# A change to a kernel

A Trainium2 kernel in raw Bass. Each change is traced through the code before it is run; then its result is given, and at the end why.

## The inputs

From the reference program:

~~~python
kernel_name = 'mk_cond_seq_d2_seqx_r2_f2e8d7'
~~~

The reference program's inputs, by name, type and shape:

~~~text
x: float32 [64, 128, 512]
cond_2048: float32 [64, 1024]
mask_BxS_ik0: int32 [64, 128]
L0_cond_ln_g: float32 [512]
L0_cond_ln_b: float32 [512]
L0_cond_ada_w: float32 [1536, 1024]
L0_cond_ada_b: float32 [1536]
L0_cond_in_proj_w: float32 [2048, 512]
L0_cond_conv_w: float32 [1024, 4]
L0_cond_conv_b: float32 [1024]
L0_cond_x_proj_w: float32 [96, 1024]
L0_cond_dt_proj_w: float32 [1024, 64]
L0_cond_dt_proj_b: float32 [1024]
L0_cond_A_log: float32 [1024, 16]
L0_cond_D_param: float32 [1024]
L0_cond_out_proj_w: float32 [512, 1024]
L1_cond_norm_scale: float32 [512]
L1_cond_norm_bias: float32 [512]
L1_cond_Wq: float32 [512, 512]
L1_cond_bq: float32 [512]
L1_cond_Wk: float32 [512, 512]
L1_cond_bk: float32 [512]
L1_cond_Wv: float32 [512, 512]
L1_cond_bv: float32 [512]
L1_cond_film_emb_W: float32 [1024, 1024]
L1_cond_film_emb_b: float32 [1024]
L1_cond_film_norm_scale: float32 [512]
L1_cond_film_norm_bias: float32 [512]
L1_cond_film_out_W: float32 [512, 512]
L1_cond_film_out_b: float32 [512]
~~~

## The kernel

This version passes the check below. Parts that the changes do not touch are left out, as marked.

~~~python
from contextlib import ExitStack
import concourse.bass as bass
from concourse import mybir
F32 = mybir.dt.float32
I32 = mybir.dt.int32
ALU = mybir.AluOpType
ACT = mybir.ActivationFunctionType
AX = mybir.AxisListType
P = 128
D = 512
DI = 1024
NST = 16
# ... lines 13 to 18 left out
KI = DI // P
GB = 2
GT = GB * P
UNITS = NST * 4
XD = RANK + 2 * NST
def wait(eng, sem, value):
    if isinstance(value, int) and value <= 0:
        return
    eng.wait_ge(sem, value)
# ... lines 28 to 72 stand in the diff
    def sem(name):
        return ctx.enter_context(nc.semaphore(name))
    x_in = sb("x_in", [P, GB, D])
    stats = sb("stats", [P, GB, 6])
    mv = sb("mv", [P, GB, 2])
    lnv = sb("lnv", [P, GB])
    rstd = sb("rstd", [P, GB])
    nmr = sb("nmr", [P, GB])
    xnF = [sb(f"xnF{i}", [P, KD, GT]) for i in range(2)]
    xin = [sb(f"xin{i}", [P, 2, GB, TAPS - 1 + P]) for i in range(2)]
    u = [sb(f"u{i}", [P, KI, GT]) for i in range(2)]
    tmp = [sb(f"tmp{i}", [P, D]) for i in range(2)]
    xd = sb("xd", [XD + 1, GT])
    dt = [sb(f"dt{i}", [P, 2, GT]) for i in range(2)]
# ... lines 87 to 119 stand in the diff
        return 0 <= at + d < NG
    def side_at(at):
        return [(kind, j, d, slots) for kind, j, d, slots in SIDE if inside(at, d)]
    def sigs_at(at):
        return [(kind, j, d) for kind, j, d, _ in side_at(at) if kind in SIGS]
# ... lines 125 to 141 stand in the diff
        with eng.Fori(0, (NG - 4) // 2) as i:
            body(i * 2 + 1, 1)
            body(i * 2 + 2, 2)
        for at in range(NG - 3, NG + 1):
            body(at, at)
    block = ctx.enter_context(nc.Block())
    @block.sync
    def _(sp):
        def load_b(sp, g, k):
# ... lines 151 to 158 stand in the diff
            n = gq * GB + b
            sp_wait(sp, x1_done, n)
            sp.dma_start(gb[:, :], io["gate"][bass.ds(n, 1), :].rearrange("b d -> (b d)").partition_broadcast(P)).then_inc(gate_loaded, 16)
            sp_wait(sp, x1_stored, n * 16)
            sp.dma_start(xres[:, :], io["x"][bass.ds(n, 1), :, :].rearrange("b t d -> (b t) d")).then_inc(xres_loaded, 16)
        def keep(sp, gq, b):
            n = gq * GB + b
            sp_wait(sp, x1_done, n + 1)
            sp.dma_start(io["x1"][bass.ds(n, 1), :, :].rearrange("b t d -> (b t) d"), xres[:, :]).then_inc(x1_stored, 16)
        def body(g, at):
            ge, gp, gq = g + 2, g + 1, g - 1
            if inside(at, 2):
                sp_wait(sp, filled["XN"], ge * 2)
# ... lines 172 to 178 left out
            if inside(at, 1):
                sp_wait(sp, xd_done, gp + 1)
                for k in range(4):
                    sp_wait(sp, b_loaded[k], 16 * gp)
                    sp_wait(sp, c_loaded[k], 16 * gp)
                sp.dma_start(io["b"], xd[RANK:XD, :]).then_inc(b_stored, 16)
                sp_wait(sp, b_stored, 16 * gp + 16)
                load_b(sp, gp, 0)
                load_b(sp, gp, 1)
                load_c(sp, gp, 0)
                load_b(sp, gp, 2)
                load_c(sp, gp, 1)
                load_b(sp, gp, 3)
                load_c(sp, gp, 2)
        over_groups(sp, body)
# ... lines 194 to 223 stand in the diff
                    last = pe.transpose(out[:, s:s + P], yz[:, b, k * P:(k + 1) * P], C["ident"][:, :])
            last.then_inc(yt_done, 1)
        def piece(kind, j, out, part, own, par):
            half, two = part // 2, (2 * (part % 2), 2 * (part % 2) + 1)
            if kind == "Z":
                b, hf = Z_BLOCK[j]
                last = pe.matmul(out[:, :], xnF[par][:, part, b * P:(b + 1) * P],
                                 W["in"][:, part, DI + hf * D:DI + (hf + 1) * D], start=(part == 0), stop=(part == KD - 1))
# ... lines 232 to 238 stand in the diff
                    for b in range(GB):
                        s, k = (e * GB + b) * P, 2 * j + e
                        last = pe.transpose(out[:, s:s + P], x_in[:, b, k * P:(k + 1) * P], C["ident"][:, :])
            elif kind == "XI":
                if part == 0:
                    wait(pe, xn_done, own * 2 + 2)
                e = 2 * j + half
                for k in two:
                    last = pe.matmul(out[:, half * GT:(half + 1) * GT], W["in"][:, k, e * P:(e + 1) * P],
                                     xnF[par][:, k, :], start=(k == 0), stop=(k == KD - 1))
            elif kind == "CV":
                if part == 0:
                    wait(pe, xin_done, own * 4 + (j + 1))
                e = 2 * j + half
                for t in two:
                    last = pe.matmul(out[:, half * GT:(half + 1) * GT].rearrange("p (b t) -> p b t", b=GB),
                                     W["conv"][:, e, t, :], xin[j % 2][:, half, :, t:t + P], start=(t == 0), stop=(t == TAPS - 1))
            elif kind == "XP":
                if part == 0:
                    wait(pe, u_done, own * 4 + 4)
                for k in (2 * part, 2 * part + 1):
                    last = pe.matmul(out[0:XD, 0:GT], W["x"][:, k, 0:XD], u[par][:, k, :], start=(k == 0), stop=(k == KI - 1))
            elif kind == "DT":
                wait(pe, xd_done, own + 1)
                for i in range(2):
                    e = 2 * j + i
                    last = pe.matmul(out[:, i * GT:(i + 1) * GT], W["dt"][:, e * P:(e + 1) * P], xd[:, :], start=True, stop=True)
            if part == PARTS[kind] - 1:
                last.then_inc(filled[kind], 1)
# ... lines 268 to 294 stand in the diff
    def _(act):
        act.preload_act_table_set("natural_log_exp_and_others")
# ... lines 297 to 304 stand in the diff
            wait(act, filled[kind], nth(kind, j, own))
            if kind == "XN":
                for part in range(2):
                    for b in range(GB):
                        k, s = 2 * j + part, (part * GB + b) * P
                        last = act.activation(xnF[par][:, k, b * P:(b + 1) * P], src[:, s:s + P], ACT.Identity,
                                              scale=C["gm0"][:, bass.ds(own * GB + b, 1), k], bias=C["bm0"][:, bass.ds(own * GB + b, 1), k])
                last.then_inc(xn_done, 1)
            elif kind == "XI":
                wait(act, filled["CV"], own * 4 + (j - 1))
                act.activation(xin[j % 2][:, :, :, TAPS - 1:].rearrange("p e b t -> p (e b) t"),
                               src[:, :].rearrange("p (e b t) -> p (e b) t", e=2, b=GB), ACT.Copy).then_inc(xin_done, 1)
            elif kind == "XP":
                wait(act, b_stored, 16 * own)
                act.activation(xd[0:XD, :], src[0:XD, 0:GT], ACT.Copy).then_inc(xd_done, 1)
        def staged(kind, j, stage, src, t, own, old):
            if stage == 0:
                wait(act, filled[kind], nth(kind, j, own))
                if old:
                    wait(act, EMPTIED[old[0]], nth(*old))
                if kind == "Z":
                    act.activation(t[:, :], src[:, :], ACT.Exp, scale=-1.0).then_inc(step0[kind], 1)
                elif kind == "CV":
                    for e in range(2):
                        last = act.activation(t[:, e * GT:(e + 1) * GT], src[:, e * GT:(e + 1) * GT], ACT.Exp, scale=-1.0,
                                              bias=C["ncb"][:, 2 * j + e:2 * j + e + 1])
                    last.then_inc(step0[kind], 1)
                else:
                    act.activation(t[:, :], src[:, :], ACT.Abs).then_inc(step0[kind], 1)
            elif stage == 1:
                wait(act, step0[kind], nth(kind, j, own))
                if kind == "DT":
                    act.activation(t[:, :], t[:, :], ACT.Exp, scale=-1.0).then_inc(step1[kind], 1)
                else:
                    act.activation(t[:, :], t[:, :], ACT.Ln, bias=1.0).then_inc(step1[kind], 1)
            else:
                wait(act, step1[kind], nth(kind, j, own))
                if kind == "DT":
# ... lines 343 to 357 stand in the diff
            late = [(e, at - 1, g - 1) for e in (work(at - 1, UNITS) if at > FIRST else [])]
            side = late + [(e, at, g) for e in work(at, 0)]
# ... lines 360 to 389 stand in the diff
                        act.activation(x_in[:, b, :], x_in[:, b, :], ACT.Identity, scale=rstd[:, b:b + 1],
                                       bias=nmr[:, b:b + 1]).then_inc(xhat_done, 1)
        over_groups(act, body)
# ... lines 393 to 416 stand in the diff
            else:
                wait(dve, filled[kind], nth(kind, j, own))
            if kind == "Z":
                b, hf = Z_BLOCK[j]
                wait(dve, yz_done, own * 4 + 2 * hf)
                dve.tensor_tensor(zs[:, b, :], src[:, :], t[:, :], ALU.mult).then_inc(zs_done, 1)
            elif kind == "O":
                wait(dve, gate_loaded, own * 32 + 16 * (j + 1))
                dve.tensor_tensor(gb[:, :], src[:, :], gb[:, :], ALU.mult).then_inc(og_done, 1)
            elif kind == "CV":
                wait(dve, dmm_done, own * 4 - 8 + (j + 1))
                wait(dve, filled["XP"], own - 1)
                for e in range(2):
                    last = dve.scalar_tensor_tensor(u[par][:, 2 * j + e, :], src[:, e * GT:(e + 1) * GT],
                                                    C["cb"][:, 2 * j + e:2 * j + e + 1], t[:, e * GT:(e + 1) * GT],
# ... lines 432 to 473 stand in the diff
                        dve.bn_stats(stats[:, b, :], x_in[:, b, :]).then_inc(bn_done, 1)
                if inside(at, 2) and q == Q_AGGR:
# ... lines 476 to 484 stand in the diff
        over_groups(dve, body)
    @block.gpsimd
    def _(gps):
        def scale_b(g, p):
            j, n = p // 8, 2 * (p % 8)
            wait(gps, scan_done, g * UNITS + 2 * (p - B_RING + 1))
            if p < 8 and p % 2 == 0:
                wait(gps, b_loaded[p // 2], 16 * g + 16)
            if p % 8 == 0:
# ... lines 494 to 515 stand in the diff
                        gps.tensor_tensor(xres[:, :], xres[:, :], gb[:, :], ALU.add).then_inc(x1_done, 1)
        over_groups(gps, body)
def attention(nc, ctx, NG, C, io):
    def sb(name, shape, dt=F32):
        return ctx.enter_context(nc.sbuf_tensor("p3_" + name, shape, dt))
    def sem(name):
        return ctx.enter_context(nc.semaphore(name))
# ... lines 523 to 530 left out
    mv = sb("mv1", [P, GB, 2])
    rstd = sb("rstd1", [P, 2, GB])
# ... lines 533 to 545 left out
    at = sb("at", [P, GB, KD, P])
# ... lines 547 to 560 left out
    s = {n: sem("p3_" + n) for n in names}
    f = {n: sem("p3_filled_" + n) for n in ("XN", "K", "V", "Q", "ET", "QT", "AT", "Y", "HT", "F")}
# ... lines 563 to 573 left out
    def _(sp):
# ... lines 575 to 582 left out
        def body(g, S, A, B, Cc):
            sg, a, c = g + 2, g + 1, g - 1
            if S:
                sp_wait(sp, s["ln1_done"], sg * GB)
# ... lines 587 to 589 left out
            if A:
                sp_wait(sp, s["mask_done"], a)
                sp.dma_start(mask_i[:, :].rearrange("p (b t) -> p b t", b=GB),
                             io["mask"][bass.ds(a * GB, GB), :].partition_broadcast(P)).then_inc(s["mask_loaded"], 16)
            if Cc:
                sp_wait(sp, s["out_stored"], c * 16)
                sp.dma_start(xr[:, :, :], io["x1"][bass.ds(c * GB, GB), :, :].rearrange("b t d -> t b d")).then_inc(s["xr_loaded"], 16)
                sp_wait(sp, s["f_done"], c * GB + GB)
# ... lines 598 to 601 left out
    def _(pe):
        ident = C["ident"][:, :]
# ... lines 604 to 611 left out
        def body(g, S, A, B, Cc):
# ... lines 613 to 620 left out
            if A:
                for j in range(2):
# ... lines 623 to 628 left out
                    last.then_inc(f["XN"], 1)
# ... lines 630 to 645 left out
            if A:
                if isinstance(g, int) and g == -1:
                    pe.wait_ge(s["w_in"], 16 * 11)
                for j in range(2):
                    wait(pe, s["xn_done"], a * 2 + 2)
# ... lines 651 to 691 left out
    def _(act):
        act.preload_act_table_set("natural_log_exp_and_others")
        def body(g, S, A, B, Cc):
# ... lines 695 to 699 left out
            if A:
                if isinstance(g, int) and g == -1:
                    act.wait_ge(s["w_in"], 16 * 11)
                for j in range(2):
                    wait(act, f["XN"], a * 2 + (j + 1))
                    wait(act, f["Q"], a * 2)
                    for e in range(2):
                        k = 2 * j + e
                        last = act.activation(xnF[:, k, :], banks[1][j][:, e * GT:(e + 1) * GT], ACT.Identity,
                                              scale=cols[:, 0, k:k + 1], bias=cols[:, 1, k:k + 1])
# ... lines 710 to 752 left out
    def _(dve):
        def by_head(t):
            return t.rearrange("p (h e) -> p h e", e=HD)
        def body(g, S, A, B, Cc):
# ... lines 757 to 853 left out
            def sum_queries(b):
                wait(dve, s["qe_done"], a * 2 + (b + 1))
                dve.tensor_reduce(qsum[:, b, :], by_head(q[:, b, :]), AX.X, ALU.add).then_inc(s["qsum_r"], 1)
# ... lines 857 to 864 left out
    def _(gps):
        gps.wait_ge(s["w_in"], 16 * 11)
        def body(g, S, A, B, Cc):
            a, c = g + 1, g - 1
            if Cc:
                wait(gps, s["xr_loaded"], c * 16 + 16)
                for b in range(GB):
                    gps.tensor_tensor(xr[:, b, :], xr[:, b, :], bo[:, :], ALU.add).then_inc(s["xb_done"], 1)
                for b in range(GB):
                    wait(gps, s["hsig_done"], c * 2 + (b + 1))
                    wait(gps, f["F"], c * 2 + (b - 1))
                    gps.tensor_tensor(hF[:, b, :], hp[:, b, :], ht[:, b, :], ALU.mult).then_inc(s["hF_done"], 1)
            if A:
                for j in range(2):
                    wait(gps, s["rk_done"], a + 1)
                    blk = k_e[:, 2 * j:2 * j + 2, :].rearrange("p k (b t) -> p (k b) t", b=GB)
                    r = ksum[:, 2 * j:2 * j + 2, :].rearrange("p k b -> p (k b)").unsqueeze(2).broadcast_to([P, 4, P])
                    gps.tensor_tensor(blk, blk, r, ALU.mult).then_inc(s["es_done"], 1)
                for b in range(GB):
                    wait(gps, s["qmax_done"], a * 2 + (b + 1))
                    blk = q[:, b, :].rearrange("p (h e) -> p h e", e=HD)
                    gps.tensor_tensor(blk, blk, qmax[:, b, :].unsqueeze(2).broadcast_to([P, NH, HD]), ALU.subtract).then_inc(s["qsub_done"], 1)
        over_groups(gps, body)
def setup(nc, ctx, NB, W, C, io):
    def sb(name, shape, dt=F32):
        return ctx.enter_context(nc.sbuf_tensor(name, shape, dt))
    def sem(name):
        return ctx.enter_context(nc.semaphore(name))
# ... lines 893 to 905 left out
    cond_in, early_in, cols_in, gbias_in, weights_in, gate_out = (
        sem(n) for n in ("cond_in", "early_in", "cols_in", "gbias_in", "weights_in", "gate_out"))
    mats_in = [sem(f"mats_in{k}") for k in range(KC)]
    cleared, mod_copied, mod_turned = (sem(n) for n in ("cleared", "mod_copied", "mod_turned"))
    silu_e, silu_v, mod_done, mod_v, gate_v, a_exp = (sem(n) for n in ("silu_e", "silu_v", "mod_done", "mod_v", "gate_v", "a_exp"))
# ... lines 911 to 913 left out
    def _(sp):
# ... lines 915 to 917 left out
        sp.dma_start(C["ident"][:, :], io["ident"]).then_inc(early_in, 16)
        sp.dma_start(C["cw"][:, :, :], io["conv_w"]).then_inc(early_in, 16)
# ... lines 920 to 925 left out
        sp.dma_start(C["cb"][:, :], io["conv_b"]).then_inc(weights_in, 16)
        sp.dma_start(C["A"][:, :, :], io["A_log"].rearrange("(k p) n -> p k n", p=P)).then_inc(weights_in, 16)
        sp.dma_start(C["dcol"][:, :], io["D"]).then_inc(weights_in, 16)
        sp.dma_start(W["dt"][0:RANK, :], io["dtT"]).then_inc(weights_in, 16)
        sp.dma_start(W["dt"][XD:XD + 1, :], io["dt_b"]).then_inc(weights_in, 16)
        sp.dma_start(W["x"][:, :, :], io["xT"].rearrange("(k p) n -> p k n", p=P)).then_inc(weights_in, 16)
        for k in range(KD):
            sp.dma_start(W["in"][:, k, :], io["inT"].rearrange("(k p) n -> p k n", p=P)[:, k, :]).then_inc(weights_in, 16)
        sp.dma_start(W["out"][:, :, :], io["outT"].rearrange("(k p) n -> p k n", p=P)).then_inc(weights_in, 16)
# ... lines 935 to 939 left out
    def _(act):
        act.preload_act_table_set("natural_log_exp_and_others")
        act.wait_ge(cond_in, 16)
        act.activation(ec[:, :, :], cT[:, :, :], ACT.Exp, scale=-1.0).then_inc(silu_e, 1)
        act.wait_ge(weights_in, 16 * (7 + KD))
        act.activation(C["A"][:, :, :], C["A"][:, :, :], ACT.Exp).then_inc(a_exp, 1)
# ... lines 946 to 960 left out
    def _(dve):
        dve.wait_ge(silu_e, 1)
        dve.tensor_scalar(ec[:, :, :], ec[:, :, :], 1.0, None, ALU.add).then_inc(silu_v, 1)
# ... lines 964 to 966 left out
        dve.tensor_tensor(cT[:, :, :], cT[:, :, :], ec[:, :, :], ALU.mult).then_inc(silu_v, 1)
# ... lines 968 to 972 left out
        dve.tensor_scalar(one_plus[:, 0, :], cols[:, SCALE, :], 1.0, None, ALU.add).then_inc(mod_v, 1)
        dve.tensor_scalar(one_plus[:, 1, :], cols[:, F_SCALE, :], 1.0, None, ALU.add).then_inc(mod_v, 1)
# ... lines 975 to 979 left out
        dve.tensor_tensor(gate[:, :], ps[4][0:NB, :], gbias[:, :], ALU.add).then_inc(gate_v, 1)
        dve.wait_ge(mod_v, 2)
        dve.wait_ge(mod_turned, 1)
        for i, (scale, shift, g, b, gm, bm) in enumerate(((1, 0, LN_G, LN_B, "gm0", "bm0"), (2, 3, F_G, F_B, "gm1", "bm1"))):
            for k in range(KD):
                sc = turned[scale][:, k * P:k * P + NB]
                dve.tensor_scalar(C[gm][:, :, k], sc, one_plus[:, i, k:k + 1], cols[:, g, k:k + 1], ALU.add, ALU.mult)
                dve.tensor_scalar(t0[:, i, k, :], sc, one_plus[:, i, k:k + 1], cols[:, b, k:k + 1], ALU.add,
                                  ALU.mult).then_inc(mod_v, 1)
        dve.wait_ge(mod_v, 2 + 2 * KD)
        for i, (shift, bias, bm) in enumerate(((0, SHIFT, "bm0"), (3, F_SHIFT, "bm1"))):
            for k in range(KD):
                dve.scalar_tensor_tensor(C[bm][:, :, k], turned[shift][:, k * P:k * P + NB], cols[:, bias, k:k + 1],
                                         t0[:, i, k, :], ALU.add, ALU.add)
        dve.wait_ge(weights_in, 16 * (7 + KD))
        for e in range(KI):
            dve.tensor_scalar(W["skip"][:, e, :], C["ident"][:, :], C["dcol"][:, e:e + 1], None, ALU.mult)
# ... lines 997 to 1003 stand in the diff
def program(nc, io, NB):
    NG = NB // GB
    with ExitStack() as all_parts:
        def const(stack, where, name, shape):
            where[name] = stack.enter_context(nc.sbuf_tensor("c_" + name, shape, F32))
        C, W = {}, {}
# ... lines 1010 to 1025 left out
def arrays_of(inputs):
# ... lines 1027 to 1036 left out
    return {
# ... lines 1038 to 1048 left out
        "n_g": col(i[L1 + "norm_scale"]), "n_b": col(i[L1 + "norm_bias"]),
        "Wq": i[L1 + "Wq"], "Wk": i[L1 + "Wk"], "Wv": i[L1 + "Wv"], "Wo": i[L1 + "film_out_W"],
        "bq": i[L1 + "bq"], "bk": col(i[L1 + "bk"]), "bv": i[L1 + "bv"], "bo": i[L1 + "film_out_b"],
    }
def kernel(**inputs):
    import numpy as _np
# ... lines 1055 to 1061 stand in the diff
    io["gate"] = nc.dram_tensor("gate_scratch", (NB, D), F32, kind="Internal").ap()
    io["b"] = nc.dram_tensor("b_scratch", (2 * NST, GT), F32, kind="Internal").ap()
    io["x1"] = nc.dram_tensor("x1_scratch", (NB, P, D), F32, kind="Internal").ap()
    io["out"] = nc.dram_tensor("out_0", (NB, P, D), F32, kind="ExternalOutput").ap()
    program(nc, io, NB)
    r = _run(nc, [arrays], core_ids=[0])
    return r.results[0]["out_0"]
~~~

## The check

Each version is built for the chip and then run in the instruction-level simulator with its race detector on. The run must end, and the outputs must be finite and agree with the reference within bounds. A version can fail by a data race, a semaphore race, a deadlock, NaN or inf, wrong values, a read of memory that it has not written, or a refusal by the build. The simulator fills memory that was never written with NaN and refuses most reads of bytes that still belong to an earlier tile.

## Change 1, to the kernel above

~~~diff
--- before.py
+++ after.py
@@ -28,45 +28,54 @@
 def sp_wait(sp, sem, value):
     wait(sp, sem, value)
     sp.nop(nofuse=True)
+KINDS = "GDGDDGDD"
+D_PAIRS = [p for p, kind in enumerate(KINDS) if kind == "D"]
+G_PAIRS = [p for p, kind in enumerate(KINDS) if kind == "G"]
+ND, NGP = len(D_PAIRS), len(G_PAIRS)
+D_ACC = [6, 10, 11, 15, 17]
+G_ACC = [7, 12, 17]
+G_LAG = 3
 SIDE = [
-    ("Z", 0, 0, [0, 1, 1, 2]),
-    ("XI", 2, 1, [3, 4, 5, 6]),
-    ("DT", 1, 0, [6]),
-    ("Z", 1, 0, [7, 8, 9, 10]),
-    ("O", 0, -1, [11, 12, 13, 13, 14, 15, 16, 17]),
+    ("Z", 0, 0, [0, 0, 2, 2]),
+    ("DT", 1, 0, [2]),
+    ("Z", 1, 0, [3, 4, 5, 5]),
+    ("XI", 2, 1, [7, 8, 8, 9]),
+    ("O", 0, -1, [9, 10, 12, 13, 13, 14, 14, 15]),
+    ("CV", 1, 1, [16, 16, 18, 18]),
     ("DT", 2, 0, [18]),
-    ("O", 1, -1, [18, 19, 20, 21, 21, 22, 23, 24]),
-    ("CV", 1, 1, [25, 26, 27, 28]),
-    ("XI", 3, 1, [29, 30, 30, 32]),
+    ("XI", 3, 1, [19, 20, 20, 21]),
+    ("O", 1, -1, [24, 24, 25, 25, 26, 27, 28, 29]),
+    ("CV", 2, 1, [29, 30, 30, 32]),
     ("DT", 3, 0, [33]),
-    ("CV", 2, 1, [33, 34, 35, 36]),
-    ("CV", 3, 1, [37, 38, 38, 39]),
-    ("Z", 2, 0, [40, 41, 42, 42]),
-    ("Z", 3, 0, [44, 45, 45, 46]),
-    ("XP", 0, 1, [47, 48, 49, 50]),
-    ("XN", 0, 2, [50]),
-    ("XN", 1, 2, [51]),
-    ("DT", 0, 1, [53]),
-    ("XI", 0, 2, [53, 54, 55, 56]),
-    ("XI", 1, 2, [57, 57, 58, 59]),
-    ("CV", 0, 2, [60, 61, 62, 62]),
+    ("CV", 3, 1, [33, 34, 34, 35]),
+    ("Z", 2, 0, [37, 37, 39, 40]),
+    ("XP", 0, 1, [41, 41, 42, 42]),
+    ("XN", 0, 2, [46]),
+    ("XN", 1, 2, [46]),
+    ("Z", 3, 0, [46, 47, 48, 48]),
+    ("DT", 0, 1, [50]),
+    ("XI", 0, 2, [50, 51, 51, 52]),
+    ("XI", 1, 2, [53, 53, 56, 56]),
+    ("CV", 0, 2, [57, 57, 58, 59]),
 ]
+BANKS = 3
 SIGS = ("Z", "CV", "DT")
 PARTS = {"Z": 4, "O": 8, "XI": 4, "CV": 4, "XP": 4, "DT": 1, "XN": 1}
 Z_BLOCK = [(0, 0), (1, 0), (0, 1), (1, 1)]
 A_AFTER = {"Z": 2, "CV": 2, "DT": 2, "XN": 2, "XI": 2, "XP": 2}
-D_AFTER = {"Z": 4, "CV": 4, "DT": 4, "O": 3}
+DT_COPY = 6
+D_AFTER = {"Z": 4, "CV": 4, "DT": 4, "O": 2}
 G_AFTER = {"O": 4}
-TD_LAG, TP_LAG = 4, 7
-DMM_AT = [60, 14, 30, 46]
-YZ_AT = [22, 38, 54, 70]
-YT_AT = [24, 40, 56, 72]
-YF_AFTER = 3
-Q_STATS, Q_AGGR, Q_RSTD, Q_NMR, Q_XHAT = 40, 41, 43, 45, 47
-H_RING = 2
+YZ_AT = [18, 34, 50, 66]
+YT_AT = [20, 36, 52, 68]
+YF_AT = [22, 38, 54, 70]
+DMM_AT = [6, 22, 38, 54]
+Q_STATS, Q_AGGR, Q_RSTD, Q_NMR, Q_XHAT = 34, 35, 38, 40, 42
 B_RING = 4
+A_RING = 4
+C_RING = 4
 PAIRS = UNITS // 2
-BLOCKS = UNITS // 4
+FAR = 1e30
 def mamba(nc, ctx, NG, W, C, io):
     def sb(name, shape, dt=F32):
         return ctx.enter_context(nc.sbuf_tensor(name, shape, dt))
@@ -87,33 +96,32 @@
     du = [sb(f"du{i}", [P, 2, GT]) for i in range(2)]
     bc = sb("bc", [P, 2, NST, GT])
     dbu = [sb(f"dbu{i}", [P, 2, 2, GT]) for i in range(B_RING)]
-    hS = [sb(f"hS{i}", [P, 2, 2, GT]) for i in range(H_RING)]
-    hC = [sb(f"hC{i}", [P, 2, 2, GT]) for i in range(2)]
+    hS = [sb(f"hS{i}", [P, 2, 2, GT]) for i in range(2)]
+    hC = [sb(f"hC{i}", [P, 2, 2, GT]) for i in range(C_RING)]
     zs = sb("zs", [P, GB, D])
     yz = sb("yz", [P, GB, 2 * P])
-    yzF = sb("yzF", [P, KI, GB, P])
+    yzF = [[sb(f"yzF{j}{i}", [P, 2, GB, P]) for i in range(2 if j < 2 else 1)] for j in range(4)]
     gb = sb("gb", [P, D])
     xres = sb("xres", [P, D])
-    bank = [ctx.enter_context(nc.psum_tensor(f"side{i}", [P, 512], F32)) for i in range(2)]
-    dA = [ctx.enter_context(nc.psum_tensor(f"dA{i}", [P, 2, GB, P], F32)) for i in range(2)]
-    hP = ctx.enter_context(nc.psum_tensor("hP", [P, 2, 2, GT], F32))
-    Y = [ctx.enter_context(nc.psum_tensor(f"Y{i}", [P, GB, 2 * P], F32)) for i in range(2)]
+    bank = [ctx.enter_context(nc.psum_tensor(f"side{i}", [P, 512], F32)) for i in range(BANKS)]
+    dA = ctx.enter_context(nc.psum_tensor("dA", [P, A_RING, 2, GT], F32))
+    Y = ctx.enter_context(nc.psum_tensor("Y", [P, GB, 2 * P], F32))
     x_loaded, xres_loaded, gate_loaded, x1_stored, b_stored = (
         sem(n) for n in ("x_loaded", "xres_loaded", "gate_loaded", "x1_stored", "b_stored"))
     b_loaded = [sem(f"b_loaded{k}") for k in range(4)]
     c_loaded = [sem(f"c_loaded{k}") for k in range(4)]
     init_done, dA_ready, dbu_ready, scan_done, hcD_done, hcP_done, yD_done, yP_done = (
         sem(n) for n in ("init_done", "dA_ready", "dbu_ready", "scan_done", "hcD_done", "hcP_done", "yD_done", "yP_done"))
-    bn_done, stats_done, lnv_done, rstd_done, nmr_done, xhat_done = (
-        sem(n) for n in ("bn_done", "stats_done", "lnv_done", "rstd_done", "nmr_done", "xhat_done"))
+    bn_done, stats_done, lnv_done, rstd_done, neg_done, nmr_done, xhat_done = (
+        sem(n) for n in ("bn_done", "stats_done", "lnv_done", "rstd_done", "neg_done", "nmr_done", "xhat_done"))
     filled = {k: sem("filled_" + k) for k in PARTS}
     xn_done, xin_done, u_done, xd_done, dt_done, zs_done, og_done = (
         sem(n) for n in ("xn_done", "xin_done", "u_done", "xd_done", "dt_done", "zs_done", "og_done"))
     step0, step1, sig_done = ({k: sem(f"{s}_{k}") for k in SIGS} for s in ("step0", "step1", "sig"))
-    du_done, dmm_done, yz_done, yt_done, yzf_done, x1_done = (
-        sem(n) for n in ("du_done", "dmm_done", "yz_done", "yt_done", "yzf_done", "x1_done"))
+    du_done, dtc_done, dmm_done, yz_done, yt_done, yzf_done, x1_done = (
+        sem(n) for n in ("du_done", "dtc_done", "dmm_done", "yz_done", "yt_done", "yzf_done", "x1_done"))
     PER_GROUP = {"Z": 4, "XN": 2, "XI": 4, "CV": 4, "XP": 1, "DT": 4, "O": 2}
-    EMPTIED = {"Z": zs_done, "XN": xn_done, "XI": xin_done, "CV": u_done, "XP": xd_done, "DT": dt_done, "O": og_done}
+    EMPTIED = {"Z": zs_done, "XN": xn_done, "XI": xin_done, "CV": u_done, "XP": xd_done, "DT": dtc_done, "O": og_done}
     def nth(kind, j, g):
         return g * PER_GROUP[kind] + (j + 1)
     def inside(at, d):
@@ -125,17 +133,23 @@
     FIRST = -2
     side_base = {at: sum(len(side_at(i)) for i in range(FIRST, at)) for at in range(FIRST, NG + 1)}
     sig_base = {at: sum(len(sigs_at(i)) for i in range(FIRST, at)) for at in range(FIRST, NG + 1)}
-    def two_before(c, at, g, listed):
+    def earlier(back, c, at, g, listed):
         own = listed(at)
-        if c >= 2:
-            return (*own[c - 2][:2], g + own[c - 2][2])
-        back = [(*e[:3], -1) for e in listed(at - 1)]
-        if len(back) < 2 and at - 2 >= FIRST:
-            back = [(*e[:3], -2) for e in listed(at - 2)] + back
-        if len(back) + c < 2:
-            return None
-        kind, j, d, off = back[c - 2]
-        return kind, j, g + (d + off)
+        i, a = c - back, at
+        while i < 0:
+            a -= 1
+            if a < FIRST:
+                return None
+            i += len(listed(a))
+        kind, j, d = listed(a)[i][:3]
+        return kind, j, g + (d + a - at)
+    def bank_freed(eng, g, q):
+        old, go = (q - A_RING, g) if q >= A_RING else (q - A_RING + UNITS, g - 1)
+        j, p = old // NST, old % NST // 2
+        if KINDS[p] == "D":
+            wait(eng, hcD_done, go * 4 * ND + (j * ND + D_PAIRS.index(p) + 1))
+        else:
+            wait(eng, scan_done, go * UNITS + (old + 1))
     def over_groups(eng, body):
         for at in (-2, -1, 0):
             body(at, at)
@@ -151,8 +165,8 @@
             sp_wait(sp, dbu_ready, g * PAIRS - 8 + 2 * (k + 1))
             sp.dma_start(bc[:, 0, 4 * k:4 * k + 4, :], io["b"][4 * k:4 * k + 4, :].partition_broadcast(P)).then_inc(b_loaded[k], 16)
         def load_c(sp, g, k):
-            sp_wait(sp, hcD_done, g * BLOCKS - 4 + (k + 1))
-            sp_wait(sp, hcP_done, g * BLOCKS - 4 + (k + 1))
+            sp_wait(sp, hcD_done, g * 4 * ND - ND + sum(i <= 2 * k + 1 for i in D_PAIRS))
+            sp_wait(sp, hcP_done, g * 4 * NGP - NGP + sum(i <= 2 * k + 1 for i in G_PAIRS))
             sp.dma_start(bc[:, 1, 4 * k:4 * k + 4, :],
                          io["b"][NST + 4 * k:NST + 4 * k + 4, :].partition_broadcast(P)).then_inc(c_loaded[k], 16)
         def residual(sp, gq, b):
@@ -194,30 +208,32 @@
         sp.wait_ge(x1_stored, 16 * NG * GB)
     @block.tensor
     def _(pe):
-        def accumulate(src, j):
+        def accumulate(src):
             for n in range(2):
                 for k in range(2):
                     for b in range(GB):
-                        last = pe.matmul(Y[j % 2][:, b, k * P:(k + 1) * P], src[:, n, k, b * P:(b + 1) * P], C["ident"][:, :],
+                        last = pe.matmul(Y[:, b, k * P:(k + 1) * P], src[:, n, k, b * P:(b + 1) * P], C["ident"][:, :],
                                          start=False, stop=False, is_transpose=True, skip_group_check=True)
             return last
-        def vector_pair(g, i):
-            wait(pe, hcD_done, g * BLOCKS + (i + 1))
-            accumulate(hC[i % 2], i // 4).then_inc(yD_done, 1)
-        def gpsimd_pair(g, i):
-            wait(pe, hcP_done, g * BLOCKS + (i + 1))
-            accumulate(hS[i % 2], i // 4).then_inc(yP_done, 1)
+        def vector_pair(g, j, m):
+            i = j * ND + m
+            wait(pe, hcD_done, g * 4 * ND + (i + 1))
+            accumulate(hC[i % C_RING]).then_inc(yD_done, 1)
+        def gpsimd_pair(g, j, m):
+            i = j * NGP + m
+            wait(pe, hcP_done, g * 4 * NGP + (i + 1))
+            accumulate(hS[i % 2]).then_inc(yP_done, 1)
         def skip_term(g, j, par):
-            wait(pe, yzf_done, g * 4 + (j - 1))
+            wait(pe, yzf_done, g * 4 + j)
             wait(pe, u_done, g * 4 + (j + 1))
             for b in range(GB):
                 for k in range(2):
-                    last = pe.matmul(Y[j % 2][:, b, k * P:(k + 1) * P], u[par][:, 2 * j + k, b * P:(b + 1) * P],
+                    last = pe.matmul(Y[:, b, k * P:(k + 1) * P], u[par][:, 2 * j + k, b * P:(b + 1) * P],
                                      W["skip"][:, 2 * j + k, :], start=(b == 0 and k == 0), stop=False, skip_group_check=True)
             last.then_inc(dmm_done, 1)
         def turn_y(g, j):
             wait(pe, yz_done, g * 4 + (j + 1))
-            out = Y[j % 2][:, :, :].rearrange("p b c -> p (b c)")
+            out = Y[:, :, :].rearrange("p b c -> p (b c)")
             for k in range(2):
                 for b in range(GB):
                     s = (k * GB + b) * P
@@ -232,7 +248,7 @@
             elif kind == "O":
                 if part == 0:
                     wait(pe, yzf_done, own * 4 + 4)
-                last = pe.matmul(out[:, :], yzF[:, part, j, :], W["out"][:, part, :], start=(part == 0), stop=(part == KI - 1))
+                last = pe.matmul(out[:, :], yzF[part // 2][par if part < 4 else 0][:, part % 2, j, :], W["out"][:, part, :], start=(part == 0), stop=(part == KI - 1))
             elif kind == "XN":
                 wait(pe, xhat_done, own * GB + GB)
                 for e in range(2):
@@ -268,27 +284,30 @@
         def body(g, at):
             side = side_at(at)
             for q in range(UNITS):
-                i = (q - TD_LAG) // 4
-                if (q - TD_LAG) % 4 == 0 and inside(at, 0 if i >= 0 else -1):
-                    vector_pair(g if i >= 0 else g - 1, i % BLOCKS)
-                i = (q - TP_LAG) // 4
-                if (q - TP_LAG) % 4 == 0 and inside(at, 0 if i >= 0 else -1):
-                    gpsimd_pair(g if i >= 0 else g - 1, i % BLOCKS)
                 for j in range(4):
-                    d = 1 if j == 0 else 0
-                    if q == DMM_AT[j] and inside(at, d):
-                        skip_term(g + d, j, (at + d) % 2)
-                    d = 0 if YT_AT[j] < UNITS else -1
-                    if q == YT_AT[j] % UNITS and inside(at, d):
-                        turn_y(g + d, j)
+                    t = YT_AT[j]
+                    if q == t % UNITS and inside(at, -(t // UNITS)):
+                        turn_y(g - t // UNITS, j)
+                for j in range(4):
+                    if q == DMM_AT[j] and inside(at, 0):
+                        skip_term(g, j, at % 2)
+                for j in range(4):
+                    for m in range(ND):
+                        t = 16 * j + D_ACC[m]
+                        if q == t % UNITS and inside(at, -(t // UNITS)):
+                            vector_pair(g - t // UNITS, j, m)
+                    for m in range(NGP):
+                        t = 16 * j + G_ACC[m]
+                        if q == t % UNITS and inside(at, -(t // UNITS)):
+                            gpsimd_pair(g - t // UNITS, j, m)
                 for c, (kind, j, d, slots) in enumerate(side):
                     for part in range(PARTS[kind]):
                         if q == slots[part]:
                             if part == 0:
-                                old = two_before(c, at, g, side_at)
+                                old = earlier(BANKS, c, at, g, side_at)
                                 if old:
                                     wait(pe, EMPTIED[old[0]], nth(*old))
-                            piece(kind, j, bank[(side_base[at] + c) % 2], part, g + d, (at + d) % 2)
+                            piece(kind, j, bank[(side_base[at] + c) % BANKS], part, g + d, (at + d) % 2)
         pe.wait_ge(init_done, 6)
         over_groups(pe, body)
     @block.scalar
@@ -297,8 +316,7 @@
         act.wait_ge(init_done, 6)
         def decay(g, q, e):
             j, n = q // NST, q % NST
-            last = act.activation(dA[q % 2][:, e, :, 1:P], dt[j % 2][:, e, :].rearrange("p (b t) -> p b t", b=GB)[:, :, 1:P],
-                                  ACT.Exp, scale=C["A"][:, 2 * j + e, n:n + 1])
+            last = act.activation(dA[:, q % A_RING, e, :], dt[j % 2][:, e, :], ACT.Exp, scale=C["A"][:, 2 * j + e, n:n + 1])
             if e == 1:
                 last.then_inc(dA_ready, 1)
         def simple(kind, j, src, own, par):
@@ -343,15 +361,20 @@
                     act.activation(t[:, :], t[:, :], ACT.Ln, bias=1.0).then_inc(sig_done[kind], 1)
                 else:
                     act.activation(t[:, :], t[:, :], ACT.Exp, scale=-1.0).then_inc(sig_done[kind], 1)
-        def take_y(g, j):
+        def copy_dt(j, src, own):
+            wait(act, du_done, own * 4 + (j + 1))
+            wait(act, dA_ready, own * UNITS + 16 * (j - 1))
+            act.activation(dt[j % 2][:, :, :].rearrange("p e (b t) -> p (e b) t", b=GB)[:, :, 1:P],
+                           src[:, :].rearrange("p (e t) -> p e t", t=P)[:, :, 1:P], ACT.Copy).then_inc(dtc_done, 1)
+        def take_y(g, j, par):
             wait(act, yt_done, g * 4 + (j + 1))
-            wait(act, filled["O"], g * 2)
-            act.activation(yzF[:, 2 * j:2 * j + 2, :, :].rearrange("p k b t -> p (k b t)"),
-                           Y[j % 2][:, :, :].rearrange("p b c -> p (b c)"), ACT.Copy).then_inc(yzf_done, 1)
+            wait(act, filled["O"], (g - 1) * 2 if j < 2 else g * 2)
+            act.activation(yzF[j][par if j < 2 else 0][:, :, :, :].rearrange("p k b t -> p (k b t)"),
+                           Y[:, :, :].rearrange("p b c -> p (b c)"), ACT.Copy).then_inc(yzf_done, 1)
         def work(at, off):
             side, s = [], 0
             for c, (kind, j, d, slots) in enumerate(side_at(at)):
-                side.append((kind, j, d, slots[-1], (side_base[at] + c) % 2, s if kind in SIGS else None, off))
+                side.append((kind, j, d, slots[-1], (side_base[at] + c) % BANKS, s if kind in SIGS else None, off))
                 s += kind in SIGS
             return side
         def body(g, at):
@@ -360,30 +383,39 @@
             def stages(q, stage, later):
                 for (kind, j, d, end, bk, s, off), of, go in side:
                     if kind in SIGS and q == end + A_AFTER[kind] + later - off:
-                        staged(kind, j, stage, bank[bk], tmp[(sig_base[of] + s) % 2], go + d, two_before(s, of, go, sigs_at))
+                        staged(kind, j, stage, bank[bk], tmp[(sig_base[of] + s) % 2], go + d, earlier(2, s, of, go, sigs_at))
             for q in range(UNITS):
                 if inside(at, 0):
-                    wait(act, scan_done, g * UNITS + (q - 1))
+                    bank_freed(act, g, q)
                     if q % NST == 0:
-                        wait(act, dt_done, g * 4 + (q // NST + 1))
+                        wait(act, dtc_done, g * 4 + (q // NST + 1))
                     decay(g, q, 0)
-                stages(q, 1, 1)
+                stages(q, 2, 2)
                 if inside(at, 0):
                     decay(g, q, 1)
-                stages(q, 2, 1)
+                stages(q, 1, 1)
                 stages(q, 0, 0)
                 for (kind, j, d, end, bk, s, off), of, go in side:
+                    if kind == "DT" and q == end + DT_COPY - off:
+                        copy_dt(j, bank[bk], go + d)
                     if kind in ("XN", "XI", "XP") and q == end + A_AFTER[kind] - off:
                         simple(kind, j, bank[bk], go + d, (of + d) % 2)
                 for j in range(4):
-                    d = 0 if YT_AT[j] + YF_AFTER < UNITS else -1
-                    if q == (YT_AT[j] + YF_AFTER) % UNITS and inside(at, d):
-                        take_y(g + d, j)
+                    t = YF_AT[j]
+                    if q == t % UNITS and inside(at, -(t // UNITS)):
+                        take_y(g - t // UNITS, j, (at - t // UNITS) % 2)
                 if inside(at, 2) and q == Q_RSTD:
                     wait(act, stats_done, g + 3)
                     act.activation(lnv[:, :], mv[:, :, 1], ACT.Ln, bias=C["eps"][:, 0:1]).then_inc(lnv_done, 1)
                     wait(act, lnv_done, g + 3)
                     act.activation(rstd[:, :], lnv[:, :], ACT.Exp, scale=-0.5).then_inc(rstd_done, 1)
+                if inside(at, 2) and q == Q_NMR:
+                    wait(act, rstd_done, g + 3)
+                    act.activation(mv[:, :, 0], mv[:, :, 0], ACT.Copy, scale=-1.0).then_inc(neg_done, 1)
+                    wait(act, neg_done, g + 3)
+                    for b in range(GB):
+                        last = act.activation(nmr[:, b:b + 1], mv[:, b, 0:1], ACT.Copy, scale=rstd[:, b:b + 1])
+                    last.then_inc(nmr_done, 1)
                 if inside(at, 2) and q == Q_XHAT:
                     wait(act, nmr_done, g + 3)
                     for b in range(GB):
@@ -393,24 +425,27 @@
     @block.vector
     def _(dve):
         for i in range(2):
-            dve.memset(dA[i][:, :, :, 0:1], 0.0).then_inc(init_done, 1)
+            dve.memset(dt[i][:, :, :].rearrange("p e (b t) -> p (e b) t", b=GB)[:, :, 0:1], FAR).then_inc(init_done, 1)
             dve.memset(xin[i][:, :, :, 0:TAPS - 1], 0.0).then_inc(init_done, 1)
         dve.memset(xd[XD:XD + 1, :], 1.0).then_inc(init_done, 1)
         dve.memset(W["dt"][RANK:XD, :], 0.0).then_inc(init_done, 1)
         dve.wait_ge(init_done, 6)
-        def readout(g, i):
-            n, k = 4 * (i % 4), i % 4
-            wait(dve, scan_done, g * UNITS + (4 * i + 2))
-            wait(dve, c_loaded[k], 16 * g + 16)
-            wait(dve, yD_done, g * BLOCKS + (i - 1))
-            dve.tensor_tensor(hC[i % 2][:, :, :, :], hP[:, :, :, :],
+        def readout(g, j, m):
+            p, i = D_PAIRS[m], j * ND + m
+            n, k = 2 * p, 2 * p % A_RING
+            wait(dve, scan_done, g * UNITS + (16 * j + n + 2))
+            if j == 0:
+                wait(dve, c_loaded[p // 2], 16 * g + 16)
+            wait(dve, yD_done, g * 4 * ND + (i - C_RING + 1))
+            dve.tensor_tensor(hC[i % C_RING][:, :, :, :], dA[:, k:k + 2, :, :],
                               bc[:, 1, n:n + 2, :].unsqueeze(2).broadcast_to([P, 2, 2, GT]), ALU.mult).then_inc(hcD_done, 1)
         def gate_y(g, j):
-            wait(dve, yP_done, g * BLOCKS + 4 * (j + 1))
+            wait(dve, yP_done, g * 4 * NGP + NGP * (j + 1))
+            wait(dve, yD_done, g * 4 * ND + ND * (j + 1))
             wait(dve, zs_done, g * 4 + 2 * (j // 2 + 1))
             wait(dve, yt_done, g * 4 + j)
             s = (j % 2) * 2 * P
-            dve.tensor_tensor(yz[:, :, :], Y[j % 2][:, :, :], zs[:, :, s:s + 2 * P], ALU.mult).then_inc(yz_done, 1)
+            dve.tensor_tensor(yz[:, :, :], Y[:, :, :], zs[:, :, s:s + 2 * P], ALU.mult).then_inc(yz_done, 1)
         def side_dve(kind, j, src, t, own, par):
             if kind in SIGS:
                 wait(dve, sig_done[kind], nth(kind, j, own))
@@ -432,42 +467,44 @@
                                                     ALU.add, ALU.mult)
                 last.then_inc(u_done, 1)
             elif kind == "DT":
-                wait(dve, dA_ready, own * UNITS + 16 * (j - 1))
-                dve.scalar_tensor_tensor(dt[j % 2][:, :, :].rearrange("p e t -> p (e t)"), src[:, :], 0.0, t[:, :],
-                                         ALU.max, ALU.add).then_inc(dt_done, 1)
+                dve.scalar_tensor_tensor(src[:, :], src[:, :], 0.0, t[:, :], ALU.max, ALU.add).then_inc(dt_done, 1)
                 wait(dve, dt_done, own * 4 + (j + 1))
                 wait(dve, dbu_ready, own * PAIRS + 8 * (j - 1))
-                dve.tensor_tensor(du[j % 2][:, :, :], dt[j % 2][:, :, :], u[par][:, 2 * j:2 * j + 2, :], ALU.mult).then_inc(du_done, 1)
+                dve.tensor_tensor(du[j % 2][:, :, :].rearrange("p e t -> p (e t)"), src[:, :],
+                                  u[par][:, 2 * j:2 * j + 2, :].rearrange("p e t -> p (e t)"), ALU.mult).then_inc(du_done, 1)
         def work(at, off):
             side, s = [], 0
             for c, (kind, j, d, slots) in enumerate(side_at(at)):
-                side.append((kind, j, d, slots[-1], (side_base[at] + c) % 2, s if kind in SIGS else 0, off))
+                side.append((kind, j, d, slots[-1], (side_base[at] + c) % BANKS, s if kind in SIGS else 0, off))
                 s += kind in SIGS
             return side
         def body(g, at):
             late = [(e, at - 1, g - 1) for e in (work(at - 1, UNITS) if at > FIRST else [])]
             side = late + [(e, at, g) for e in work(at, 0)]
             for q in range(UNITS):
-                i, r = q // 4, q % 4
+                j, n = q // NST, q % NST
                 if inside(at, 2) and q == Q_AGGR:
                     wait(dve, bn_done, g * GB + 3 * GB)
                 if inside(at, 0):
                     wait(dve, dA_ready, g * UNITS + (q + 1))
                     wait(dve, dbu_ready, g * PAIRS + (q // 2 + 1))
-                    if r == 0:
-                        wait(dve, hcD_done, g * BLOCKS + i)
-                    if r == 2:
-                        wait(dve, yP_done, g * BLOCKS + (i - 1))
-                    out = hP[:, r, :, :] if r < 2 else hS[i % 2][:, r - 2, :, :]
-                    dve.tensor_tensor_scan(out.rearrange("p e t -> p (e t)"), dA[q % 2][:, :, :, :].rearrange("p e b t -> p (e b t)"),
+                    p, half = n // 2, n % 2
+                    if KINDS[p] == "D":
+                        out = dA[:, q % A_RING, :, :]
+                    else:
+                        i = j * NGP + G_PAIRS.index(p)
+                        if half == 0:
+                            wait(dve, yP_done, g * 4 * NGP + (i - 1))
+                        out = hS[i % 2][:, half, :, :]
+                    dve.tensor_tensor_scan(out.rearrange("p e t -> p (e t)"), dA[:, q % A_RING, :, :].rearrange("p e t -> p (e t)"),
                                            dbu[(q // 2) % B_RING][:, q % 2, :, :].rearrange("p e t -> p (e t)"),
                                            0.0, ALU.mult, ALU.add).then_inc(scan_done, 1)
-                    if r == 2:
-                        readout(g, i)
+                    if KINDS[p] == "D" and half == 1:
+                        readout(g, j, D_PAIRS.index(p))
                 for j in range(4):
-                    d = 0 if YZ_AT[j] < UNITS else -1
-                    if q == YZ_AT[j] % UNITS and inside(at, d):
-                        gate_y(g + d, j)
+                    t = YZ_AT[j]
+                    if q == t % UNITS and inside(at, -(t // UNITS)):
+                        gate_y(g - t // UNITS, j)
                 if inside(at, 2) and q == Q_STATS:
                     wait(dve, x_loaded, g * 16 + 48)
                     for b in range(GB):
@@ -476,9 +513,6 @@
                     for b in range(GB):
                         last = dve.bn_aggr(mv[:, b, :], stats[:, b, :])
                     last.then_inc(stats_done, 1)
-                if inside(at, 2) and q == Q_NMR:
-                    wait(dve, rstd_done, g + 3)
-                    dve.scalar_tensor_tensor(nmr[:, :], mv[:, :, 0], -1.0, rstd[:, :], ALU.mult, ALU.mult).then_inc(nmr_done, 1)
                 for (kind, j, d, end, bk, s, off), of, go in side:
                     if kind in D_AFTER and q == end + D_AFTER[kind] - off:
                         side_dve(kind, j, bank[bk], tmp[(sig_base[of] + s) % 2], go + d, (of + d) % 2)
@@ -494,22 +528,25 @@
                 wait(gps, du_done, g * 4 + (j + 1))
             gps.tensor_tensor(dbu[p % B_RING][:, :, :, :], du[j % 2][:, :, :].unsqueeze(1).broadcast_to([P, 2, 2, GT]),
                               bc[:, 0, n:n + 2, :].unsqueeze(2).broadcast_to([P, 2, 2, GT]), ALU.mult).then_inc(dbu_ready, 1)
-        def readout(g, i):
-            n, k = 4 * (i % 4) + 2, i % 4
-            wait(gps, scan_done, g * UNITS + (4 * i + 4))
-            wait(gps, c_loaded[k], 16 * g + 16)
+        def readout(g, j, m):
+            p, i = G_PAIRS[m], j * NGP + m
+            n = 2 * p
+            wait(gps, scan_done, g * UNITS + (16 * j + n + 2))
+            if j == 0:
+                wait(gps, c_loaded[p // 2], 16 * g + 16)
             h = hS[i % 2][:, :, :, :]
             gps.tensor_tensor(h, h, bc[:, 1, n:n + 2, :].unsqueeze(2).broadcast_to([P, 2, 2, GT]), ALU.mult).then_inc(hcP_done, 1)
         def body(g, at):
-            for i in range(BLOCKS):
+            for p in range(PAIRS):
                 if inside(at, 0):
-                    scale_b(g, 2 * i)
-                if inside(at, 0 if i >= 2 else -1):
-                    readout(g if i >= 2 else g - 1, (i - 2) % BLOCKS)
-                if inside(at, 0):
-                    scale_b(g, 2 * i + 1)
+                    scale_b(g, p)
+                for j in range(4):
+                    for m in range(NGP):
+                        t = 8 * j + G_PAIRS[m] + G_LAG
+                        if p == t % PAIRS and inside(at, -(t // PAIRS)):
+                            readout(g - t // PAIRS, j, m)
                 for kind, j, d, slots in SIDE:
-                    if kind == "O" and (slots[-1] + G_AFTER[kind]) // 4 + 1 == i and inside(at, d):
+                    if kind == "O" and (slots[-1] + G_AFTER[kind]) // 2 + 2 == p and inside(at, d):
                         n = (g + d) * GB + j
                         wait(gps, og_done, n + 1)
                         wait(gps, xres_loaded, n * 16 + 16)
@@ -997,7 +1034,7 @@
         dve.tensor_scalar(C["ncb"][:, :], C["cb"][:, :], -1.0, None, ALU.mult)
         dve.memset(C["eps"][:, :], EPS)
         dve.wait_ge(a_exp, 1)
-        dve.tensor_scalar(C["A"][:, :, :], C["A"][:, :, :], -1.0, None, ALU.mult)
+        dve.tensor_scalar(C["A"][:, :, :], C["A"][:, :, :], 1e-26, -1.0, ALU.max, ALU.mult)
     @block.gpsimd
     def _(gps):
         gps.memset(mod[:, :, :], 0.0).then_inc(cleared, 1)
@@ -1055,7 +1092,7 @@
     import concourse.bacc as _bacc
     from concourse import mybir as _mybir
     from concourse.bass_utils import run_bass_kernel_spmd as _run
-    nc = _bacc.Bacc("TRN2", target_bir_lowering=False, num_devices=1)
+    nc = _bacc.Bacc("TRN2", target_bir_lowering=False, num_devices=1, dynamic_dma_scratch_size=1024)
     arrays = {f"in_{k}": _np.ascontiguousarray(v) for k, v in arrays_of(inputs).items()}
     NB = arrays["in_x"].shape[0]
     io = {k[3:]: nc.dram_tensor(k, v.shape, _mybir.dt.from_np(v.dtype), kind="ExternalInput").ap() for k, v in arrays.items()}
~~~

### Trace

1. The diff in order.
   - New `KINDS`, `D_PAIRS`, `G_PAIRS` and accumulate slots; `SIDE` is retimed and reordered; `BANKS = 3`, `A_RING = 4`, `C_RING = 4`.
   - SBUF: `hC` goes from 2 to 4 buffers, `yzF` is split, `hS` is fixed at 2.
   - PSUM: three `side` banks, one `dA` of four slots, one `Y`; `hP` goes.
   - Semaphores: `neg_done` and `dtc_done` are new, and `EMPTIED["DT"]` becomes `dtc_done`.
   - `earlier` replaces `two_before`; `bank_freed` is new.
   - SP: `load_c` counts per kind.
   - PE: `accumulate`, `skip_term`, `turn_y` use one `Y`; `O` reads the split `yzF`.
   - ACT: whole-slot `decay`, `copy_dt`, `take_y` with parity, `nmr`.
   - DVE: `FAR` memset, in-place scan in `dA`, `readout` from `dA`, DT in place in its bank; `nmr` removed.
   - Pool: pair loop and retimed `readout`.
   - Setup: clamp of `A`; smaller DMA scratch.

2. Space. PSUM: each `side` is 2 KiB (3 banks), `dA` is 4·2·256·4 = 8 KiB (4 banks), `Y` is 2·256·4 = 2 KiB (1 bank). The sum is 8, the limit exactly. SBUF: `hC` adds 8 KiB and `yzF` goes from 8 to 12 KiB, so +12 KiB, against a scratch cut to 1024. The total cannot be formed, since tensors are left out.

3. `dA` ring. Does ACT overwrite a slot still in use? For q=0 `old`=60, p=6, kind D, wait `hcD_done >= (g-1)*20+19`; at g=0 that is negative and skipped. For q=4, old=0, pair 0 is G, wait `scan_done >= g*64+1`. For q=6, old=2, pair 1 is D, wait `hcD_done >= g*20+1`. For q=63, old=59, pair 5 is G, wait `g*64+60`. Each slot is its own bank, and `bank_freed` closes both overwrite and bank collision.

4. Can that ring stall? ACT at slot q needs at most DVE's readout at q-3. DVE at q needs ACT's decay q. DVE side work at `end+4` needs ACT stage 2, issued at `end+4` before `decay(g, q, 1)`. No cycle there.

5. DT. Stage 0 is Abs, then Exp, Ln, then DVE writes `src` in place, waits `dt_done`, and writes `du`. `copy_dt` at `end+6` waits `du_done own*4+j+1` and `dA_ready own*64+16*(j-1)`. Slots: j=1 at 8, j=2 at 24, j=3 at 39, j=0 at 56; decay needs them at 16, 32, 48, 64. `EMPTIED["DT"]` is the copy, the bank's last reader. Closed.

6. `FAR`. The memset writes t=0 of each (e, b); `copy_dt` writes `1:P` only. `A` is at most -1e-26 after `ALU.max, ALU.mult`, so the exponent is at most -1e4 and the decay is 0, which resets the scan at every block. `du` now reads the bank, so 1e30 never enters it.

7. `Y` in one bank. `skip_term` j=1 at slot 22 waits `yzf_done >= g*4+1`; pairs of j=0 end at slot 17, `gate_y` at 18 waits `yD_done` g*20+5 and `yP_done` g*12+3, turn at 20, copy at 22. PE issues the skip term before `vector_pair` in slot 22. The order is a chain of waits.

8. `hC` and `hS`. Readout i waits `yD_done g*20+i-3`, so the buffer of i-4 is consumed. Scan into `hS` waits `yP_done i-1`, so pair i-2 is consumed. Pool's readout of j=3, p=5 has t=32, thus p=0 of the next group, and `load_c` k=2 waits for it with count gp*12-3+3. Pool reaches it without needing that load.

9. `xin`. XI j waits `filled["CV"] own*4+j-1`. The fill order is CV1, CV2, CV3 of g+1, then CV0 of g+2, so counts map to the right fills. XI3 on ACT at slot 23 follows CV1 filled at slot 18. Closed.

10. `xnF`, two buffers. Readers of `xnF[at%2]` in body `at` are the Z pieces with d=0: `piece(kind, j, bank[...], part, g + d, (at + d) % 2)`. The writer is XN with d=2 on ACT, parity `(of + d) % 2` = (at+2)%2, the same buffer. What keeps XN's write behind Z's reads? ACT has only `wait(act, filled[kind], nth(kind, j, own))` with kind XN. In the old list Z 3 at [44, 45, 45, 46] stood before XN at 50 and 51, and PE finishes matmuls in program order, as the Trainium skill's tensor engine page ("TensorE: Matmul & The Clock Gate") states, so XN's fill implied Z 3's reads. The new list has XN 0 at [46], XN 1 at [46], then Z 3 at [46, 47, 48, 48].

11. By hand, body at=0. PE slot 46: XN 0 transposes, inc `filled_XN`; XN 1 transposes, inc; then Z 3 part 0 reads `xnF[0][:, 0, P:2P]` (`Z_BLOCK[3]` = (1, 1)). Slot 47 reads part 1; slot 48 reads parts 2 and 3. ACT slot 48 (46+2): both XN entries pass their fills and write `xnF[0][:, 0..3, :]` for b=0 and b=1, including every column that Z 3 reads.

12. Does another wait order them? Z 3 part 0 waits the entry three back, XP (`xd_done`), not XN. ACT slot 48 `bank_freed`: old=44, j=2, p=6, `hcD_done >= 14`; that readout waits `yD_done >= 10`, a PE instruction of slot 33. `dtc_done` for j=3 reaches back to slot 33 matmuls. DVE's G pair 5 of j=2 waits `yP_done >= 7`, PE slot 39. Z 3's fill is waited on only at ACT stage 0, slot 50. None covers parts 0 to 3, so the write after read on `xnF` is unordered. It recurs for every body with both `inside(at, 0)` and `inside(at, 2)`; the unrolled head and tail of `over_groups` imply NG of at least 4, so such bodies exist.

13. Remaining places. `take_y` for j<2 waits `filled["O"] (g-1)*2` with a doubled buffer; j of 2 or more waits g*2. ACT's `nmr` waits `rstd_done` and `neg_done`. The `O` slots come after `yzf_done own*4+4`, ACT slot 70, i.e. 6, against O at 9. All close.

14. Weighing. The `xnF` overlap of XN's write with Z 3's matmul reads holds on every schedule as an unordered pair, first at body 0, slots 46 to 48. Wrong values would be its consequence, after the detector. The unformed SBUF total is a small risk of a refusal. The forecast is a data race.

Verdict before the run: it fails with a data race (chance of passing: 5 in 100).

### Result

The version failed with a data race.

~~~text
RaceCondition: Single-core race (core 0)
WRITE(xnF0) without proper synchronization with prior op READ(xnF0) which is PE instruction #433, but this WRITE is only synchronized with PE instructions through #428.
Prior Instruction I-1319 :  PE Matmult wait:S[xd_done]>=2 out=[dt.float32@side1_set:[[512, 128], [1, 512]]] in=[dt.float32@c_in_w_set+1536:[[8192, 128], [1, 512]], dt.float32@xnF0_set+128:[[1024, 128], [1, 128]]] start_tensor_calc=True stop_tensor_calc=False tile_size=(128, 128) tile_position=(0, 0) 
Current Instruction I-4378 : ACT Activation out=[dt.float32@xnF0_set+128:[[1024, 128], [1, 128]]] in=[dt.float32@side2_set+128:[[512, 128], [1, 128]], dt.float32@c_bm0_set+20:[[256, 128], [4, 1]], dt.float32@c_gm0_set+20:[[256, 128], [4, 1]], 0] func=ActivationFunctionType.Identity 
  F
~~~

## Trying a fix

Steps 10 to 12 found this fault. The message's READ, with `xd_done` >= 2 and `xnF0` +128, is Z 3 part 0 at body 0, PE #433. Its WRITE is XN 0, part 0, b=1 of group 2 (`c_gm0` +20), covered only through PE #428.

~~~diff
--- before.py
+++ after.py
@@ -323,4 +323,5 @@
             wait(act, filled[kind], nth(kind, j, own))
             if kind == "XN":
+                wait(act, filled["Z"], own * 4 - 4)
                 for part in range(2):
                     for b in range(GB):
~~~

With own = g+2 the count is g*4+4, so all four Z fills of the buffer's previous group precede the write; own 0 and 1 skip it. No stall is seen: Z 3 ends at PE slot 48 and needs `xd_done` from ACT slot 44, while both decays of slot 48 are already issued. No space is added. XI reads of that buffer come earlier in PE order. The main risk is a second race that this one hid, likely in the many retimed places. Chance of passing: 82 in 100.

The patched version deadlocked.

~~~text
DeadlockException: Deadlock detected!
simulate(): machine quiescent with 28 timeline(s) still parked — deadlock:
  core 0 I-1363: parked on DeviceAcquire { device: Engine { engine: PE, component: WAIT_STAGE }, role: OTHER, parts: DeviceParts { mask: 65535, mode: 0 } }
  core 0 I-1363: parked on SemWait { wait: SyncWait { sync_type: semaphore, id: 177, ant_name: Some("yz_done"), wait_mode: sem_ge_imm, wait_value: Some(3), wait_reg: None }, receive_overhead_ns: 29 }
  core 0 I-1364: parked on DeviceAcquire { device: Engine { engine: PE, component: WAIT_STAGE }, role: OTHER, parts: DeviceParts { mask: 65535, mode: 0 } }
  core 0 I-1365: parked on DeviceAcquire { device: Engine { engine: PE, component: WAIT_STAGE }, role: OTHER, parts: DeviceParts { mask: 65535, mode: 0 } }
[cut]
~~~

### A second try, on top of the first

The first try shows no race now: PE has passed Z 3, and a fault that the race hid is left. PE is parked on `yz_done` >= 3, which is `turn_y(0, 2)`, slot 52. Its increment is `gate_y(0, 2)` in DVE slot 50, which waits `zs_done` >= 0*4 + 2*(2//2 + 1) = 4. The fourth increment is Z 3's multiply, issued by DVE itself at 48 + `D_AFTER` 4 = slot 52. DVE is in order, so it waits for its own later instruction. The change's Z 3 line, slots 46 to 48, set it off; the message is cut before any DVE line. Z 3 must end by slot 45. Slots 43 to 45 between XP and XN are free of side pieces. The other half, Z 1, ends at 5 and is multiplied at 9, before slot 18.

~~~diff
--- before.py
+++ after.py
@@ -51,7 +51,7 @@
     ("Z", 2, 0, [37, 37, 39, 40]),
     ("XP", 0, 1, [41, 41, 42, 42]),
+    ("Z", 3, 0, [43, 44, 44, 45]),
     ("XN", 0, 2, [46]),
     ("XN", 1, 2, [46]),
-    ("Z", 3, 0, [46, 47, 48, 48]),
     ("DT", 0, 1, [50]),
     ("XI", 0, 2, [50, 51, 51, 52]),
~~~

Z 3 runs ACT stages at 47, 48 and 49 and its DVE multiply at 49, before `gate_y` at 50. Its fill now precedes XN's, so the added wait also holds. Banks three back are emptied in time: CV 3 at 39 for Z 3, Z 2 at 44 for XN 0, XP at 44 for XN 1, Z 3 at 49 for DT 0 at 50. The sigmoid order is unchanged. A further hidden fault in the left-out lines remains possible. Chance of passing: 88 in 100.

The patched version passed the check.

The run confirms that both faults are gone in the simulator; the patched version was not run on a chip. The reorder cures both: Z 3's multiply precedes `gate_y`, and XN's fill covers Z 3's reads. That leaves `wait(act, filled["Z"], own * 4 - 4)` redundant, and the reorder alone was not run. The patch gives up the change's later place for Z 3. In the first forecast, "No stall is seen" was false: `gate_y` in slot 50 waited for DVE's slot 52. In the second try, the sentence that the Z 3 line set the stall off is too narrow: moving the gate to slot 50 is enough, since at Z 3's old slots the multiply also falls in slot 50, where `body` issues `gate_y` first.

## Why change 1 failed

Two engines need a wait that covers the last reader of a buffer before its next write. Before the change, Z 3 stood ahead of XN, and PE's in-order matmul completion made XN's fill cover it. On a chip the race can do harm: the Trainium skill's architecture page ("Trainium Architecture — The Big Picture") says engines run in parallel unless a semaphore orders them, so Z 3 could read group 2's values.

The second rule concerns one engine. An in-order engine must not wait for an increment that it issues itself later. Before the change, Z 3's multiply came in slot 50, ahead of `gate_y` for j=2 in slot 54. The change moved that gate to 50 and the multiply to 52. The wait on `filled["Z"]` could only close the race; the stall needed the multiply to come before the gate, by an earlier Z 3 or a later gate.

The trace in hindsight. The forecast was right, by the true cause of the race. Steps 10 to 12 decided it, and body 0 in steps 11 and 14 is the body of the message. One sentence of step 10 is too narrow: the Z pieces are not the only readers of `xnF[at%2]` in body `at`, since XI 0 and XI 1 with d=2 have the same parity. They read the new values behind `wait(pe, xn_done, own * 2 + 2)`, so the race is unaffected.

The trace missed the second fault. Step 7 lists the waits of `gate_y` on `yD_done` and `yP_done` but leaves out `zs_done`. The order that it gives from j=0 to j=1 holds, but it does not walk j=2, where the wait on `zs_done` is for DVE's own later instruction. Step 4's "No cycle there" holds for the `dA` ring that it examines, but not for all of DVE's side work. Step 14 leaves only the SBUF total as a further risk; the first try shows a deadlock behind the race.

Step 2 left the SBUF total open because tensors are left out; reaching the race shows that the build accepted it, with PSUM at exactly 3 + 4 + 1 = 8 banks. The remark that NG is at least 4 is an inference from `over_groups`. The patched version's pass supports the closings of steps 3, 5, 6, 8, 9 and 13 under the simulator.

To carry over. When a schedule table is reordered, list for each reused buffer the last reader of the old contents on each engine, and check that the next writer is ordered after each of them in the new issue order. Then check that no count an engine waits for needs an increment that comes later in its own order, in the same slot or a later one, directly or through another engine.
